# A change to a kernel

A Trainium2 kernel in raw Bass. Each change is traced through the code before it is run; then its result is given, and at the end why.

## The inputs

From the reference program:

~~~python
kernel_name = 'mk_xattn_seq_d2_seqx_r4_7daf2f'
~~~

The reference program's inputs, by name, type and shape:

~~~text
x: float32 [8, 256, 512]
ctx_2048: float32 [8, 256, 512]
mask_1x1xSxS2_fc1: float32 [1, 1, 256, 256]
mask_Bx1xSxS2_ff1: float32 [8, 1, 256, 256]
mask_Bx1x2048_bf1: bool [8, 1, 512]
L0_xattn_ln1_s: float32 [512]
L0_xattn_ln1_b: float32 [512]
L0_xattn_w_qkv: float32 [512, 1536]
L0_xattn_b_qkv: float32 [1536]
L0_xattn_w_ao: float32 [512, 512]
L0_xattn_b_ao: float32 [512]
L0_xattn_ln2_s: float32 [512]
L0_xattn_ln2_b: float32 [512]
L0_xattn_w_q: float32 [512, 512]
L0_xattn_b_q: float32 [512]
L0_xattn_w_kv: float32 [512, 1024]
L0_xattn_b_kv: float32 [1024]
L0_xattn_w_co: float32 [512, 512]
L0_xattn_b_co: float32 [512]
L0_xattn_ln3_s: float32 [512]
L0_xattn_ln3_b: float32 [512]
L0_xattn_w1: float32 [512, 2048]
L0_xattn_b1: float32 [2048]
L0_xattn_w2: float32 [2048, 512]
L0_xattn_b2: float32 [512]
L1_xattn_Wq: float32 [256, 256]
L1_xattn_bq: float32 [256]
L1_xattn_Wk: float32 [256, 256]
L1_xattn_bk: float32 [256]
L1_xattn_Wv: float32 [256, 256]
L1_xattn_bv: float32 [256]
~~~

## The kernel

This version passes the check below. Parts that the changes do not touch are left out, as marked.

~~~python
import concourse.bass as bass
from concourse import mybir
from contextlib import ExitStack
F32 = mybir.dt.float32
F32R = mybir.dt.float32r
U8 = mybir.dt.uint8
ALU = mybir.AluOpType
ACT = mybir.ActivationFunctionType
AX = mybir.AxisListType
P = 128
B, S, H = 8, 256, 512
NT = S // P
KT = H // P
NH, HD = 16, 32
HPG = P // HD
F = 4 * H
EPS = 1e-5
DMA = 16
# ... lines 19 to 31 left out
def counted_to(engine, value):
    return value if isinstance(value, int) else engine.to_reg(value)
# ... lines 34 to 43 left out
def attention(nc, take_sem, x_in, x_mid, x_out, context, masks, w_qkv, w_out, bias_qk, bias_v, bias_o,
              ln_s, ln_b):
    name = "attn"
    G = 2 * B
    NQK = 8
    PAIRS = NH // 2
    GROUPS = NH // HPG
# ... lines 51 to 54 left out
    NS = 4
    self = Section()
    with ExitStack() as ctx:
        sb = SbufMap(nc, name)
        def pb(n, shape):
            return ctx.enter_context(nc.psum_tensor(f"{name}_{n}", shape, F32))
        def sem(n):
            return take_sem(f"{name}_{n}")
        w_raw = sb("w_raw", [P, KT, 3 * H])
        w_lo = sb("w_lo", [P, KT, 3 * H], F32R, at=sb.where["w_raw"])
        wo_raw = sb("wo_raw", [P, KT, H])
        wo_lo = sb("wo_lo", [P, KT, H], F32R, at=sb.where["wo_raw"])
        w_hi = sb("w_hi", [P, KT, 3 * H], F32R)
        wo_hi = sb("wo_hi", [P, KT, H], F32R)
        bqk = [sb(f"bqk{i}", [P, NQK]) for i in range(2)]
# ... lines 70 to 73 left out
        ident = sb("ident", [P, P])
# ... lines 75 to 85 left out
        qk_hi = sb("qk_hi", [P, NQK, S], F32R)
        qk_lo = sb("qk_lo", [P, NQK, S], F32R)
        q_stack = sb("q_stack", [P, NH, S], F32R)
        k_stack = sb("k_stack", [P, NH, S], F32R)
        v = sb("v", [P, 2, NT, H])
        mask_raw = sb("mask_raw", [P, NT, S])
        mask_mul = sb("mask_mul", [P, NT, S])
# ... lines 93 to 113 stand in the diff
        w_hi_made, w_lo_made = sem("w_hi_made"), sem("w_lo_made")
        ident_made = sem("ident_made")
        x_loaded, res_loaded, stored = sem("x_loaded"), sem("res_loaded"), sem("stored")
        c_loaded, c_turned = sem("c_loaded"), sem("c_turned")
        c_copied, c_hi_made, c_lo_made = sem("c_copied"), sem("c_hi_made"), sem("c_lo_made")
# ... lines 119 to 123 left out
        qk_summed, qk_hi_made, qk_lo_made = sem("qk_summed"), sem("qk_hi_made"), sem("qk_lo_made")
        stacked = [sem(f"stacked{i}") for i in range(2)]
        k_stacked = [sem(f"k_stacked{i}") for i in range(2)]
# ... lines 127 to 135 stand in the diff
            src = w_qkv[a][:, c * H:c * H + H] if c < 3 else w_out[a]
            return src.rearrange("(k p) n -> p k n", p=P)
        def w_part(qkv, o, c):
# ... lines 139 to 153 left out
    def sync(sp, mlp):
        def load_x(g, kind):
            src = x_mid[g - B] if kind else x_in[g]
            sp.dma_start(x_ln[:, :, :], rows(src)).then_inc(x_loaded, DMA)
        def load_res(g, kind):
            src = x_mid[g - B] if kind else x_in[g]
            sp.dma_start(x_res[:, :, :], rows(src)).then_inc(res_loaded, DMA)
# ... lines 161 to 169 left out
        def stack(half, g):
# ... lines 171 to 173 left out
            sp.wait_ge(qk_lo_made, n_qk_lo_made)
# ... lines 175 to 180 left out
        for c in range(4):
            sp.dma_start(w_part(w_raw, wo_raw, c), w_src(0, c)).then_inc(w_loaded[0][c], DMA)
            if c == 0:
                sp.dma_start(bqk[0][:, :], bias_qk[0]).then_inc(bqk_loaded, DMA)
            if c == 2:
                sp.dma_start(bv_row[:, :], bias_v[0].broadcast_to([P, H])).then_inc(rows_loaded[0], DMA)
                sp.dma_start(bo_row[:, :], bias_o[0].broadcast_to([P, H])).then_inc(rows_loaded[0], DMA)
# ... lines 188 to 191 left out
        for half in range(2):
            sp.wait_ge(qk_lo_made, 4 * half + 2)
# ... lines 194 to 196 left out
        sp.dma_start(bqk[1][:, :], bias_qk[1]).then_inc(bqk_loaded, DMA)
        def step(g, kinds, first=False, last=False, more=True):
            if more:
                if kinds[2]:
                    if kinds[1]:
                        sp.wait_ge(c_turned, 2 * (g + 2 - B))
                    load_c(g + 2)
                if kinds[1]:
                    sp.wait_ge(c_lo_made, g + 2 - B)
                else:
                    sp.wait_ge(y_lo_made, g + 2)
                load_x(g + 2, kinds[2])
            if not last:
                stack(0, g + 1)
            if not first:
                store(g - 1, (int(g > B) if isinstance(g, int) else kinds[0]))
                sp.wait_ge(stored, DMA * g)
                load_res(g, kinds[0])
            if not last:
                stack(1, g + 1)
                if more and kinds[2]:
                    sp.wait_ge(mask_made, g + 3 - B)
                    load_mask(masks[1][g + 2 - B])
        step(0, (0, 0, 0), first=True)
# ... lines 221 to 231 left out
        sp.wait_ge(scored, PAIRS * G)
# ... lines 233 to 235 left out
        sp.wait_ge(o_summed, NT * G)
# ... lines 237 to 241 left out
    def gpsimd(pool, mlp):
        nc.gpsimd.memset(ident[:, :], 0.0).then_inc(ident_made, 1)
# ... lines 244 to 248 left out
        def make_rstd(g):
            n_mv_made = counted_to(pool, NT * g + NT)
            n_z_made = counted_to(pool, NT * g)
            pool.wait_ge(ident_made, 1)
            pool.wait_ge(mv_made, n_mv_made)
            if not isinstance(g, int) or g > 0:
                pool.wait_ge(z_made, n_z_made)
            nc.gpsimd.tensor_scalar(rstd[:, :], mean_var[:, :, 1], 1.0, EPS, ALU.mult, ALU.add
                                    ).then_inc(var_made, 1)
            pool.wait_ge(var_made, g + 1)
            nc.gpsimd.tensor_tensor(rstd[:, :], rstd[:, :], neg_half[:, :], ALU.pow
                                    ).then_inc(rstd_made, 1)
        def round_y(g, first=False):
            n_y_made = counted_to(pool, KT * g + KT)
            n_v_summed = counted_to(pool, NT * g)
            pool.wait_ge(ident_made, 1)
            pool.wait_ge(y_made, n_y_made)
            if not first:
                pool.wait_ge(v_summed, n_v_summed)
            nc.gpsimd.tensor_scalar(y_hi[:, :, :], y[:, :, :], 1.0, 0.0, ALU.mult, ALU.add
                                    ).then_inc(y_hi_made, 1)
        def round_c(g):
            n_c_copied = counted_to(pool, 2 * (g - B) + 2)
            n_v_summed = counted_to(pool, NT * g)
            pool.wait_ge(ident_made, 1)
            pool.wait_ge(c_copied, n_c_copied)
            pool.wait_ge(v_summed, n_v_summed)
            nc.gpsimd.tensor_scalar(c_hi[:, :, :], y[:, :, :], 1.0, 0.0, ALU.mult, ALU.add
                                    ).then_inc(c_hi_made, 1)
        def bias_res(g):
            pool.wait_ge(res_loaded, DMA * g + DMA)
# ... lines 280 to 294 stand in the diff
            elif c == 2:
                pool.wait_ge(v_summed, NT * B)
            else:
                pool.wait_ge(o_summed, NT * B)
            nc.gpsimd.dma_start(w_part(w_raw, wo_raw, c), w_src(1, c)).then_inc(w_loaded[1][c], DMA)
        def load_rows():
            pool.wait_ge(v_made, NT * B)
            nc.gpsimd.dma_start(bv_row[:, :], bias_v[1].broadcast_to([P, H])).then_inc(rows_loaded[1], DMA)
            pool.wait_ge(res_biased, B)
            nc.gpsimd.dma_start(bo_row[:, :], bias_o[1].broadcast_to([P, H])).then_inc(rows_loaded[1], DMA)
        make_rstd(0)
        round_y(0, True)
        pool.wait_ge(qk_lo_made, 4)
        stack_half(nc.gpsimd, 0, 1, k_stacked[0])
        make_rstd(1)
        pool.wait_ge(rows_loaded[0], 2 * DMA)
        bias_res(0)
# ... lines 312 to 346 stand in the diff
        mlp.load_w(nc.gpsimd, 2)
# ... lines 348 to 358 stand in the diff
            nc.scalar.activation(w_part(w_hi, wo_hi, c), w_part(w_raw, wo_raw, c), ACT.Copy
                                 ).then_inc(w_hi_made, 1)
        def scale_y(g, kind):
            for k in range(KT):
                if k == 0:
                    act.wait_ge(turned, 2 * g + 2)
                nc.scalar.activation(y[:, k, :], ps_p4[:, k, :], ACT.Identity,
                                     bias=lnb[kind][:, k:k + 1], scale=lns[kind][:, k:k + 1]
                                     ).then_inc(y_made, 1)
        def copy_c(g):
            act.wait_ge(y_lo_made, g + 1)
            for i in range(2):
                act.wait_ge(c_turned, 2 * (g - B) + i + 1)
                nc.scalar.activation(y[:, 2 * i:2 * i + 2, :], ps_p4[:, 2 * i:2 * i + 2, :],
                                     ACT.Copy).then_inc(c_copied, 1)
        def round_qk(g, c, a, first=False):
# ... lines 375 to 396 stand in the diff
            if u % 2 == 0 and not (first and grp < 2):
                act.wait_ge(pv_summed, GROUPS * g + grp - 1)
# ... lines 399 to 409 stand in the diff
        round_w(0, 1)
        act.wait_ge(bqk_loaded, DMA)
        round_qk(0, 0, 0, True)
        round_w(0, 2)
        for c in range(1, 4):
# ... lines 415 to 421 stand in the diff
                if u >= 2:
                    copy_probs(g, u - 2, first)
                elif not first:
# ... lines 425 to 433 stand in the diff
                    copy_c(g + 1)
                if reload and u < 3:
                    round_w(1, u)
                if u in QK_SLOTS[:3] and not last:
                    round_qk(g + 1, QK_SLOTS.index(u), next_a)
                if last and u == 1:
# ... lines 440 to 461 stand in the diff
            nc.vector.tensor_tensor(w_part(w_lo, wo_lo, c), w_part(w_raw, wo_raw, c),
                                    w_part(w_hi, wo_hi, c).bitcast(F32), ALU.subtract
                                    ).then_inc(w_lo_made, 1)
        def norm_stats(g):
# ... lines 466 to 468 left out
            for j in range(NT):
                n_stats_made = counted_to(dve, NT * g + j + 1)
# ... lines 471 to 485 left out
            nc.vector.tensor_tensor(c_lo[:, :, :], y[:, :, :], c_hi[:, :, :].bitcast(F32),
                                    ALU.subtract).then_inc(c_lo_made, 1)
        def split_qk(g, c, a):
# ... lines 489 to 498 stand in the diff
            if not first:
                dve.wait_ge(pv_summed, GROUPS * (g - 1))
            for j in range(NT):
                dve.wait_ge(v_summed, NT * g + j + 1)
                nc.vector.tensor_tensor(v[:, par, j, :], ps_p[:, j, :], bv_row[:, :], ALU.add
                                        ).then_inc(v_made, 1)
        def make_mask(n, scored_before):
            dve.wait_ge(mask_loaded, DMA * n + DMA)
            if scored_before is not None:
                dve.wait_ge(masked, 4 * PAIRS * scored_before)
            nc.vector.tensor_scalar(mask_mul[:, :, :], mask_raw[:, :, :], HD ** -0.5, None,
                                    ALU.mult).then_inc(mask_mul_made, 1)
            nc.vector.tensor_scalar(mask_add[:, :, :], mask_raw[:, :, :], 10000.0, -10000.0,
                                    ALU.mult, ALU.add).then_inc(mask_made, 1)
        def mask_scores(g, u, first=False, a=0):
# ... lines 514 to 517 left out
            dve.wait_ge(scored, PAIRS * g + u + 1)
            if not (first and u < NS):
                dve.wait_ge(probs_turned, 2 * (PAIRS * g + u - NS + 1))
            s = u % NS
            nc.vector.tensor_tensor(
                sc[:, s, :, :, :].rearrange("p h t k -> p h (t k)"),
                ps_s[:, :, :, :].rearrange("p h t k -> p h (t k)"),
                mask_mul[:, :, :].rearrange("p t k -> p (t k)").unsqueeze(1)
                .to_broadcast([P, 2, NT * S]), ALU.mult).then_inc(multiplied, 1)
            n_multiplied = counted_to(dve, PAIRS * g + u + 1)
            dve.wait_ge(ident_made, 1)
            dve.wait_ge(multiplied, n_multiplied)
            for i in range(4):
                h, t = i // 2, i % 2
                nc.vector.tensor_tensor_reduce(
# ... lines 533 to 558 stand in the diff
            for j in range(NT):
                dve.wait_ge(o_summed, NT * g + j + 1)
                nc.vector.tensor_tensor(x_res[:, j, :], ps_p[:, j, :], x_res[:, j, :], ALU.add
# ... lines 562 to 574 left out
        dve.wait_ge(rows_loaded[0], 2 * DMA)
        bias_v_rows(0, 0, True)
        make_mask(0, None)
        split_w(0, 3)
# ... lines 579 to 604 stand in the diff
                    norm_stats(g + 2)
                if u == 5 and not first:
                    add_res(g - 1)
                if more and u == 6:
# ... lines 609 to 613 left out
                if isinstance(g, int) and g == G - 2 and u == 5:
# ... lines 615 to 619 left out
        step(0, 0, 0, 0, first=True)
        step(1, 1, 0, 0, second=True)
# ... lines 622 to 626 left out
        step(B - 1, 1, 0, 1, reload=True)
        step(B, 0, 1, 1)
        split_w(1, 3)
        step(B + 1, 1, 1, 1)
        with dve.Fori(B // 2 + 1, B - 1) as i:
            step(2 * i, 0, 1, 1)
# ... lines 633 to 643 stand in the diff
    def tensor(pe, mlp):
        def passes(out, lhs, rhs, l_slice, r_slice, steps, done):
            n = 0
            for k in range(steps):
                for a, w in ((0, 0), (1, 0), (0, 1)):
                    ins = nc.tensor.matmul(out, l_slice(lhs[a], k), r_slice(rhs[w], k),
                                           start=(n == 0), stop=(n == 3 * steps - 1))
                    n += 1
            ins.then_inc(done, 1)
        def turn(src, done):
            for i in range(2):
                for k in (2 * i, 2 * i + 1):
                    for j in range(NT):
                        ins = nc.tensor.transpose(ps_p4[:, k, j * P:j * P + P],
                                                  src[:, j, k * P:k * P + P], ident[:, :])
                ins.then_inc(done, 1)
        def turn_x(g, first=False):
# ... lines 661 to 670 left out
        def project_qk(g, c, a, after_o=None):
            kind, tiles = CHUNKS[c]
            src = (c_hi, c_lo) if a and kind else (y_hi, y_lo)
            if c < 2:
# ... lines 675 to 705 stand in the diff
                pe.wait_ge(stacked[u // 4], stacked_by(g))
                if first:
                    pe.wait_ge(k_stacked[u // 4], DMA * HALF_DMAS)
            if not (first and u == 0):
                pe.wait_ge(multiplied, PAIRS * g + u)
            for h in range(2):
                for t in range(NT):
                    ins = nc.tensor.matmul(ps_s[:, h, t, :],
                                           q_stack[0:3 * HD, 2 * u + h, t * P:t * P + P],
# ... lines 715 to 721 stand in the diff
                for k in range(NT):
                    for t in range(NT):
                        ins = nc.tensor.transpose(ps_t[:, h, k, t * P:t * P + P],
                                                  sc[:, u % NS, h, t, k * P:k * P + P],
# ... lines 726 to 744 stand in the diff
                        ps_c[HD * h:HD * h + HD, 0:S],
                        v[:, par, k, (HPG * grp + h) * HD:(HPG * grp + h) * HD + HD],
                        probs_t[:, grp % 2, h, k, :], start=(k == 0), stop=(k == NT - 1))
            ins.then_inc(pv_summed, 1)
# ... lines 749 to 752 left out
        def step(g, par, next_a, o_a, first=False, last=False):
            for u in range(PAIRS):
# ... lines 755 to 770 left out
                if u == 2 and next_a and not last:
                    turn_c(g + 1)
                if u == 5 and not first:
                    if last:
# ... lines 775 to 781 stand in the diff
                project_v(g + 1, next_a)
        step(0, 0, 0, 0, first=True)
        with pe.Fori(0, (B - 2) // 2) as i:
# ... lines 785 to 788 left out
        with pe.Fori(B // 2, B - 1) as i:
# ... lines 790 to 792 left out
        turn_probs(G - 1, PAIRS - 2)
        weigh_v(G - 1, GROUPS - 2, 1)
        pe.wait_ge(multiplied, PAIRS * G)
        mlp.hidden(pe, 0, 0, 0)
        turn_probs(G - 1, PAIRS - 1)
        mlp.hidden(pe, 0, 1, 0)
# ... lines 799 to 805 stand in the diff
    self.ident, self.neg_half, self.ident_made = ident, neg_half, ident_made
# ... lines 807 to 813 stand in the diff
    name = "mlp"
    MT = F // P
    M = MT // 2
    LAG = 2
    RING = 4
    NCONST = 3
    WCHUNKS = 8
# ... lines 821 to 824 left out
    with ExitStack() as ctx:
        sb = SbufMap(nc, name, attn.end)
        def pb(n, shape):
            return ctx.enter_context(nc.psum_tensor(f"{name}_{n}", shape, F32))
        def sem(n):
            return take_sem(f"{name}_{n}")
# ... lines 831 to 835 left out
        w_lo = [sb(f"w_lo{c}", [P, KT, H], F32R, at=lo_at[c]) for c in range(WCHUNKS)]
        w_hi = [sb(f"w_hi{c}", [P, KT, H], F32R, at=hi_at[c]) for c in range(WCHUNKS)]
# ... lines 838 to 852 left out
        ident, neg_half = attn.ident, attn.neg_half
# ... lines 854 to 872 left out
    def load_x(sp, b):
        if isinstance(b, int) and b == 0:
            sp.wait_ge(attn.c_turned, 2 * B)
# ... lines 876 to 878 left out
    def load_res(sp, b):
        if isinstance(b, int) and b == 0:
            sp.wait_ge(attn.pv_summed, attn.groups * attn.steps)
        sp.dma_start(x_res[:, :, :], x_in[b].rearrange("(j p) d -> p j d", p=P)).then_inc(res_loaded, DMA)
    def load_w(engine, c):
        src = w1[:, c * H:c * H + H] if c < 4 else w2[(c - 4) * H:(c - 3) * H, :]
        engine.dma_start(w_raw[c][:, :, :], src.rearrange("(k p) n -> p k n", p=P)).then_inc(w_loaded[c], DMA)
# ... lines 886 to 888 left out
    def sync(sp):
        sp.wait_ge(attn.v_made, NT * attn.steps)
        sp.dma_start(b2_row[:, :], b2.broadcast_to([P, H])).then_inc(b2_loaded, DMA)
        def step(b, first=False, last=False):
            if not first:
                store(sp, b - 1)
                sp.wait_ge(stored, DMA * b)
                load_res(sp, b)
            if not last:
                load_x(sp, b + 2)
        step(0, first=True)
# ... lines 900 to 905 left out
    def make_rstd(pool, b):
        n_mv_made = counted_to(pool, NT * b + NT)
        n_z_made = counted_to(pool, NT * b)
        pool.wait_ge(ident_made, 1)
        pool.wait_ge(mv_made, n_mv_made)
        if not (isinstance(b, int) and b == 0):
            pool.wait_ge(z_made, n_z_made)
        nc.gpsimd.tensor_scalar(rstd[:, :], mean_var[:, :, 1], 1.0, EPS, ALU.mult, ALU.add).then_inc(var_made, 1)
        pool.wait_ge(var_made, b + 1)
        nc.gpsimd.tensor_tensor(rstd[:, :], rstd[:, :], neg_half[:, :], ALU.pow).then_inc(rstd_made, 1)
    def round_y(pool, b, par, early=False):
        n_y_made = counted_to(pool, KT * b + KT)
        n_h_summed = counted_to(pool, M * (b - 1))
        pool.wait_ge(ident_made, 1)
        pool.wait_ge(y_made, n_y_made)
        if isinstance(b, int) and b < 2:
            pool.wait_ge(attn.v_summed, NT * attn.steps)
        else:
            pool.wait_ge(h_summed, n_h_summed)
        nc.gpsimd.tensor_scalar(y_hi[par][:, :, :], y[:, :, :], 1.0, 0.0, ALU.mult, ALU.add
                                ).then_inc(y_hi_made, 1)
    def round_g(pool, b, m):
# ... lines 928 to 931 left out
        if isinstance(b, int) and b == 0 and m < RING:
            pool.wait_ge(attn.scored, attn.pairs * attn.steps)
# ... lines 934 to 937 left out
    def gpsimd(pool):
        def step(b, par, first=False, last=False):
            for m in range(M):
                if not (first and m == 0):
                    round_g(pool, b, m)
                if m == 2:
                    pool.wait_ge(res_loaded, DMA * b + DMA)
                    if first:
                        pool.wait_ge(b2_loaded, DMA)
                    nc.gpsimd.tensor_tensor(x_res[:, :, :], x_res[:, :, :],
                                            b2_row[:, :].unsqueeze(1).to_broadcast([P, NT, H]),
                                            ALU.add).then_inc(res_biased, 1)
                if m == 3 and not last:
                    make_rstd(pool, b + 1)
                if m == 6 and not last:
                    round_y(pool, b + 1, 1 - par)
        step(0, 0, first=True)
# ... lines 955 to 958 left out
    def round_w(act, c):
        act.wait_ge(w_loaded[c], DMA)
        if c == 4:
            act.wait_ge(attn.probs_turned, 2 * (attn.pairs * attn.steps - 2))
        if c == 5:
            act.wait_ge(attn.probs_turned, 2 * attn.pairs * attn.steps)
        if c == 6:
            act.wait_ge(attn.pv_summed, attn.groups * attn.steps)
        nc.scalar.activation(w_hi[c][:, :, :], w_raw[c][:, :, :], ACT.Copy).then_inc(w_hi_made, 1)
    def scale_y(act, b):
        if isinstance(b, int) and b == 0:
            act.wait_ge(consts_loaded, DMA * NCONST)
            act.wait_ge(attn.c_lo_made, B)
# ... lines 972 to 978 left out
    def gelus(act, b, m):
        act.wait_ge(h_summed, M * b + m + 1)
        if isinstance(b, int) and b == 0 and m < 2:
            act.wait_ge(attn.pv_summed, attn.groups * (attn.steps - 1))
# ... lines 983 to 988 left out
        def step(b, first=False, last=False):
            for m in range(M):
                if not (first and m == 0):
                    gelus(act, b, m)
                if first and m < 4:
                    round_w(act, 4 + m)
                if m == 5 and not last:
                    scale_y(act, b + 1)
        step(0, first=True)
# ... lines 998 to 1013 left out
    def normalise(dve, b):
        dve.wait_ge(rstd_made, b + 1)
        for j in range(NT):
            nc.vector.tensor_scalar(x_ln[:, j, :], x_ln[:, j, :], mean_var[:, j, 0:1], rstd[:, j:j + 1],
                                    ALU.subtract, ALU.mult).then_inc(z_made, 1)
# ... lines 1019 to 1033 left out
        def step(b, par, first=False, last=False):
            for m in range(M):
                if not (first and m < 2):
                    split_g(dve, b, m)
                if first and 1 <= m < 4:
                    split_w(dve, 4 + m)
                if m == 1 and not first:
                    add_res(dve, b - 1, 1 - par)
                if m == 2 and not last:
                    norm_stats(dve, b + 1)
                if m == 4 and not last:
                    normalise(dve, b + 1)
                if m == 6 and not last:
                    split_y(dve, b + 1, 1 - par)
        step(0, 0, first=True)
# ... lines 1049 to 1053 left out
    def turn_x(pe, b):
        pe.wait_ge(z_made, NT * b + NT)
        for i in range(2):
            for k in (2 * i, 2 * i + 1):
                for j in range(NT):
                    ins = nc.tensor.transpose(ps_x[:, k, j * P:j * P + P],
                                              x_ln[:, j, k * P:k * P + P], ident[:, :])
            ins.then_inc(turned, 1)
    def hidden(pe, b, m, par):
        first = isinstance(b, int) and b == 0
# ... lines 1064 to 1070 left out
        for i in range(2):
            col = (2 * (m % 2) + i) * P
            n = 0
            for k in range(KT):
                for w, a in ((w_hi, y_hi), (w_lo, y_hi), (w_hi, y_lo)):
                    ins = nc.tensor.matmul(ps_h[:, m % 2, i, :], w[c][:, k, col:col + P], a[par][:, k, :],
                                           start=(n == 0), stop=(n == 3 * KT - 1))
                    n += 1
        ins.then_inc(h_summed, 1)
    def output(pe, b, m, par, early=False):
# ... lines 1081 to 1083 left out
        for j in range(NT):
            n = 0
            for i in range(2):
                c, k = 4 + (2 * m + i) // KT, (2 * m + i) % KT
                for a, w in ((g_hi, w_hi), (g_lo, w_hi), (g_hi, w_lo)):
                    ins = nc.tensor.matmul(ps_o[:, par, j, :], a[:, m % RING, i, j * P:j * P + P],
# ... lines 1090 to 1092 left out
        ins.then_inc(o_added, 1)
    def tensor(pe):
        def step(b, par, first=False, second=False, last=False):
            for m in range(M):
                if not (first and m < 3):
                    hidden(pe, b, m, par)
                if m >= LAG:
                    if first and m % 2 == 0:
                        pe.wait_ge(w_lo_made, 5 + (m - LAG) // 2)
                    output(pe, b, m - LAG, par, first or second)
                elif not first:
                    output(pe, b - 1, m + M - LAG, 1 - par)
                if m == 4 and not last:
                    pe.wait_ge(y_made, KT * b + KT)
                    if first:
# ... lines 1108 to 1115 stand in the diff
        with pe.Fori(1, (B - 2) // 2) as i:
            step(2 * i, 0)
            step(2 * i + 1, 1)
# ... lines 1119 to 1122 left out
    self.load_constants, self.load_x, self.load_res, self.load_w = load_constants, load_x, load_res, load_w
    self.make_rstd, self.round_y, self.round_g = make_rstd, round_y, round_g
# ... lines 1125 to 1130 left out
def style_phase(nc, x_in, context, keep, out, wq, wk, wv, b_stack, minus_lo, bv):
    name = "style"
    C, T = S, H
    CT = C // P
    TB = T // P
    D = C // NH
    HT = P // D
    NB = NH // 2
    GROUPS = NH // 4
    HG = 2 * GROUPS
    STEPS = 16
    LAG = 6
    K_SCORE, K_MAX = 3 * D + 1, 3 * D + 3
    PAIRS = 2 * STEPS
# ... lines 1145 to 1173 left out
    with ExitStack() as ctx:
        sems = []
        def sb(n, shape, dtype=F32):
            return ctx.enter_context(nc.sbuf_tensor(f"{name}_{n}", shape, dtype))
        def pb(n, shape):
            return ctx.enter_context(nc.psum_tensor(f"{name}_{n}", shape, F32))
        def sem(n):
            sems.append(nc.alloc_semaphore(f"{name}_{n}"))
            return sems[-1]
        qk_rows = nc.dram_tensor(f"{name}_qk_rows", [2, 2, P, 3, T], F32).ap()
        max_rows = nc.dram_tensor(f"{name}_max_rows", [2, 2 * HT, T], F32).ap()
        w_hi = sb("w_hi", [P, 2, CT, C], F32R)
        w_lo = sb("w_lo", [P, 2, CT, C], F32R)
# ... lines 1187 to 1190 left out
        ident = sb("ident", [P, P])
# ... lines 1192 to 1197 left out
        qk_hi = sb("qk_hi", [P, 2, T], F32R)
        qk_lo = sb("qk_lo", [P, 2, T], F32R)
# ... lines 1200 to 1240 left out
        qk_hi_made = sem("qk_hi_made")
# ... lines 1242 to 1247 left out
        rescored, exped, weighed = sem("rescored"), sem("exped"), sem("weighed")
# ... lines 1249 to 1262 left out
        with nc.Block() as block:
# ... lines 1264 to 1411 left out
            def _(pool):
                nc.gpsimd.memset(ones_row[:, :], 1.0).then_inc(ones_made, 1)
                nc.gpsimd.memset(ones[:, :], 1.0).then_inc(ones_made, 1)
                nc.gpsimd.memset(ident[:, :], 0.0).then_inc(ident_made, 1)
# ... lines 1416 to 1420 left out
                def round_xc(b, first=False):
# ... lines 1422 to 1427 left out
                    for i in range(2):
                        nc.gpsimd.tensor_scalar(xc_hi[:, i, :, :], xc[:, i, :, :], 1.0, 0.0,
                                                ALU.mult, ALU.add).then_inc(xc_hi_made, 1)
# ... lines 1431 to 1478 left out
                def step(b, par, first=False, second=False, tail=0):
                    if not first:
                        keep_x(b - 1, second)
                        instance_stats(b - 1)
                        put_together(b - 1, 1 - par)
                    if tail < 2:
                        square_v(b + 1, 1 - par)
                    if tail < 1:
                        round_xc(b + 2)
# ... lines 1488 to 1500 left out
            def _(act):
# ... lines 1502 to 1530 left out
                def sums(b, first=False):
# ... lines 1532 to 1771 left out
            def _(pe):
# ... lines 1773 to 1776 left out
                def project(b, key):
# ... lines 1778 to 1781 left out
                    steps = [(w, a, k) for k in range(CT)
                             for w, a in ((w_hi, xc_hi), (w_lo, xc_hi), (w_hi, xc_lo))]
                    for m, (w, a, k) in enumerate(steps):
                        ins = nc.tensor.matmul(ps_a[:, half_of(b, key), 0, :],
# ... lines 1786 to 1788 left out
                def project_v(b, key):
                    i = int(key[1])
                    wait_half(b, key)
                    for tile in range(2):
                        m = 0
                        col = (2 * i + tile) * P
                        for k in range(CT):
                            for a, w in ((xc_hi, wv_hi), (xc_lo, wv_hi), (xc_hi, wv_lo)):
                                ins = nc.tensor.matmul(
# ... lines 1798 to 1802 left out
                def score_pair(b, par, s, i):
# ... lines 1804 to 1812 left out
                    for e in range(2):
                        ins = nc.tensor.matmul(ps_a[:, half_of(b, key), e, :],
# ... lines 1815 to 1818 left out
                def turn_max(b, s):
# ... lines 1820 to 1822 left out
                    for i in range(TB):
                        ins = nc.tensor.transpose(
# ... lines 1825 to 1827 left out
                def rescore_pair(b, par, s, i, first=False):
                    hg, m = s // 2, s % 2
                    j, col = 2 * (hg // 2) + m, (2 * (hg % 2) + i) * P
# ... lines 1831 to 1898 left out
def program(nc, x, context, mask1, mask2, keep, ln1_s, ln1_b, w_qkv1, b_qk1, b_v1, w_o1, b_o1,
            ln2_s, ln2_b, w_qkv2, b_qk2, b_v2, w_o2, b_o2, ln3_s, ln3_b, w1, b1, w2, b2,
            wq, wk, wv, b_stack, minus_lo, bv, out):
    x1, x2, x3 = (nc.dram_tensor(n, [B, S, H], F32).ap() for n in ("x1", "x2", "x3"))
    sems = Semaphores(nc)
    attn = attention(nc, sems, x, x1, x2, context, (mask1, mask2), (w_qkv1, w_qkv2), (w_o1, w_o2),
                     (b_qk1, b_qk2), (b_v1, b_v2), (b_o1, b_o2), (ln1_s, ln2_s), (ln1_b, ln2_b))
    mlp = mlp_section(nc, sems, attn, x2, x3, w1, w2, b1, b2, ln3_s, ln3_b)
# ... lines 1907 to 1981 left out
~~~

## The check

Each version is built for the chip and then run in the instruction-level simulator with its race detector on. The run must end, and the outputs must be finite and agree with the reference within bounds. A version can fail by a data race, a semaphore race, a deadlock, NaN or inf, wrong values, a read of memory that it has not written, or a refusal by the build. The simulator fills memory that was never written with NaN and refuses most reads of bytes that still belong to an earlier tile.

## Change 1, to the kernel above

~~~diff
--- before.py
+++ after.py
@@ -93,21 +93,20 @@
         mask_add = sb("mask_add", [P, NT, S])
         sc = sb("sc", [P, NS, 2, NT, S])
         neg_max = sb("neg_max", [P, NS, 2, NT])
-        sums = sb("sums", [P, 2, NT, HPG])
-        recip = sb("recip", [P, 2, NT, HPG])
-        recip_b = sb("recip_b", [P, NT, HPG, HD])
+        sums = sb("sums", [P, NS, 2, NT])
+        recip = sb("recip", [P, NS, 2, NT])
         probs_t = sb("probs_t", [P, 2, HPG, NT, S])
-        recip_t = sb("recip_t", [P, S])
-        cx = sb("cx", [P, GROUPS, S])
-        cx_hi = sb("cx_hi", [P, GROUPS, S], F32R)
-        cx_lo = sb("cx_lo", [P, GROUPS, S], F32R)
+        cx_hi = sb("cx_hi", [P, 2, GROUPS, S], F32R)
+        cx_lo = sb("cx_lo", [P, 2, GROUPS, S], F32R)
         y = x_ln[:, :, :].rearrange("p j d -> p (j d)").rearrange("p (k s) -> p k s", k=KT)
         ps_s = pb("ps_s", [P, 2, NT, S])
         ps_t = pb("ps_t", [P, 2, NT, S])
-        ps_r = pb("ps_r", [P, 2 * S])
+        ps_q = pb("ps_q", [P, 2, S])
         ps_c = pb("ps_c", [P, 2 * S])
         ps_p = pb("ps_p", [P, 2, H])
         ps_p4 = ps_p[:, :, :].rearrange("p b (k s) -> p (b k) s", k=2)
+        def qk_tile(c, i):
+            return ps_q[:, i, :] if c in (0, 3) else ps_p4[:, 2 * (c - 1) + i, :]
         ln_loaded, bqk_loaded = sem("ln_loaded"), sem("bqk_loaded")
         rows_loaded = [sem(f"rows_loaded{i}") for i in range(2)]
         w_loaded = [[sem(f"w_loaded{a}{i}") for i in range(4)] for a in range(2)]
@@ -127,9 +126,8 @@
         v_summed, v_made = sem("v_summed"), sem("v_made")
         scored, multiplied, masked = sem("scored"), sem("multiplied"), sem("masked")
         exped, probs_turned, probs_made = sem("exped"), sem("probs_turned"), sem("probs_made")
-        recip_made, recip_spread = sem("recip_made"), sem("recip_spread")
-        recip_turned, recip_copied = sem("recip_turned"), sem("recip_copied")
-        pv_summed, cx_made = sem("pv_summed"), sem("cx_made")
+        recip_made, normed = sem("recip_made"), sem("normed")
+        pv_summed = sem("pv_summed")
         cx_hi_made, cx_lo_made = sem("cx_hi_made"), sem("cx_lo_made")
         o_summed, res_biased, x_made = sem("o_summed"), sem("res_biased"), sem("x_made")
         def w_src(a, c):
@@ -280,15 +278,15 @@
             nc.gpsimd.tensor_tensor(x_res[:, :, :], x_res[:, :, :],
                                     bo_row[:, :].unsqueeze(1).to_broadcast([P, NT, H]),
                                     ALU.add).then_inc(res_biased, 1)
-        def round_cx(g, first=False):
-            n_cx_made = counted_to(pool, GROUPS * g + GROUPS)
-            n_o_summed = counted_to(pool, NT * g)
+        def norm_probs(g, u):
+            n_recip_made = counted_to(pool, PAIRS * g + u + 1)
             pool.wait_ge(ident_made, 1)
-            pool.wait_ge(cx_made, n_cx_made)
-            if not first:
-                pool.wait_ge(o_summed, n_o_summed)
-            nc.gpsimd.tensor_scalar(cx_hi[:, :, :], cx[:, :, :], 1.0, 0.0, ALU.mult, ALU.add
-                                    ).then_inc(cx_hi_made, 1)
+            pool.wait_ge(recip_made, n_recip_made)
+            for i in range(4):
+                h, t = i // 2, i % 2
+                ins = nc.gpsimd.tensor_scalar(sc[:, u % NS, h, t, :], sc[:, u % NS, h, t, :],
+                                              recip[:, u % NS, h, t:t + 1], 0.0, ALU.mult, ALU.add)
+            ins.then_inc(normed, 1)
         def load_w(c):
             if c < 2:
                 pool.wait_ge(qk_summed, NQK * (B - 1) + 6 + 2 * c)
@@ -312,35 +310,43 @@
         pool.wait_ge(qk_lo_made, 8)
         stack_half(nc.gpsimd, 1, 1, k_stacked[1])
         def step(g, cross_next=False, first=False, last=False, more=True):
-            if not last:
-                round_y(g + 1)
-                if cross_next:
+            for u in range(PAIRS):
+                if u > 0:
+                    norm_probs(g, u - 1)
+                elif not first:
+                    norm_probs(g - 1, PAIRS - 1)
+                if u == 1:
+                    if last:
+                        mlp.round_y(pool, 0, 0)
+                    else:
+                        round_y(g + 1)
+                if u == 3 and cross_next and not last:
                     round_c(g + 1)
-            if not first:
-                round_cx(g - 1, isinstance(g, int) and g == 1)
-            if isinstance(g, int) and g == B:
-                load_w(3)
-                pool.wait_ge(rows_loaded[1], 2 * DMA)
-            if more:
-                make_rstd(g + 2)
-            if not first:
-                bias_res(g)
+                if u == 6:
+                    if more:
+                        make_rstd(g + 2)
+                    elif not last:
+                        mlp.make_rstd(pool, 0)
+                    if isinstance(g, int) and g == B:
+                        load_w(3)
+                    if isinstance(g, int) and g == B - 2:
+                        load_w(0)
+                if u == 7 and not first:
+                    if isinstance(g, int) and g == B:
+                        pool.wait_ge(rows_loaded[1], 2 * DMA)
+                    bias_res(g)
         step(0, first=True)
-        step(1)
-        with pool.Fori(2, B - 1) as g:
+        with pool.Fori(1, B - 2) as g:
             step(g)
-        for c in range(3):
-            load_w(c)
+        step(B - 2)
+        load_w(1)
+        load_w(2)
         step(B - 1, True)
         load_rows()
         step(B, True)
         with pool.Fori(B + 1, G - 2) as g:
             step(g, True)
-        round_y(G - 1)
-        round_c(G - 1)
-        round_cx(G - 3)
-        mlp.make_rstd(pool, 0)
-        bias_res(G - 2)
+        step(G - 2, True, more=False)
         pool.wait_ge(v_summed, NT * G)
         mlp.load_w(nc.gpsimd, 0)
         mlp.load_w(nc.gpsimd, 1)
@@ -348,11 +354,9 @@
         pool.wait_ge(stacked[0], stacked_by(G - 1))
         pool.wait_ge(stacked[1], stacked_by(G - 1))
         mlp.load_w(nc.gpsimd, 3)
-        mlp.round_y(pool, 0, 0)
-        round_cx(G - 2)
-        bias_res(G - 1)
+        step(G - 1, True, last=True, more=False)
+        norm_probs(G - 1, PAIRS - 1)
         mlp.round_g(pool, 0, 0)
-        round_cx(G - 1)
     def scalar(act, mlp):
         def round_w(a, c):
             act.wait_ge(w_loaded[a][c], DMA)
@@ -375,22 +379,19 @@
             kind, tiles = CHUNKS[c]
             for i, t in enumerate(tiles):
                 n = 2 * c + i
-                act.wait_ge(qk_summed, NQK * g + n + 1)
+                act.wait_ge(qk_summed, NQK * g + 2 * c + 2)
                 if i == 0 and c % 2 == 0 and not first:
                     act.wait_ge(stacked[c // 2], stacked_by(g - 1))
                 col = 4 * kind + t
-                nc.scalar.activation(qk_hi[:, n, :], ps_p[:, i, 0:S], ACT.Identity,
+                nc.scalar.activation(qk_hi[:, n, :], qk_tile(c, i), ACT.Identity,
                                      bias=bqk[a][:, col:col + 1]).then_inc(qk_hi_made, 1)
         def exps(g, u, first=False):
-            if u % 2 == 0 and not (first and u < 4):
-                act.wait_ge(recip_made, GROUPS * g + u // 2 - 1)
             for i in range(4):
                 h, t = i // 2, i % 2
                 act.wait_ge(masked, 4 * (PAIRS * g + u) + i + 1)
-                col = 2 * (u % 2) + h
                 nc.scalar.activation(sc[:, u % NS, h, t, :], sc[:, u % NS, h, t, :], ACT.Exp,
                                      bias=neg_max[:, u % NS, h, t:t + 1], scale=-1.0,
-                                     accum_out=sums[:, (u // 2) % 2, t, col:col + 1]
+                                     accum_out=sums[:, u % NS, h, t:t + 1]
                                      ).then_inc(exped, 1)
         def copy_probs(g, u, first=False):
             grp = u // 2
@@ -399,11 +400,11 @@
             act.wait_ge(probs_turned, 2 * (PAIRS * g + u) + 2)
             nc.scalar.activation(probs_t[:, grp % 2, 2 * (u % 2):2 * (u % 2) + 2, :, :],
                                  ps_t[:, :, :, :], ACT.Copy).then_inc(probs_made, 1)
-        def copy_recip(g, grp):
-            act.wait_ge(recip_turned, GROUPS * g + grp + 1)
-            if not (isinstance(g, int) and g == 0 and grp == 0):
-                act.wait_ge(cx_made, GROUPS * g + grp)
-            nc.scalar.activation(recip_t[:, :], ps_r[:, 0:S], ACT.Copy).then_inc(recip_copied, 1)
+        def round_cx(g, grp, par):
+            act.wait_ge(pv_summed, GROUPS * g + grp + 1)
+            if grp == 0 and not (isinstance(g, int) and g < 2):
+                act.wait_ge(o_summed, NT * (g - 1))
+            nc.scalar.activation(cx_hi[:, par, grp, :], ps_c[:, 0:S], ACT.Copy).then_inc(cx_hi_made, 1)
         act.wait_ge(ln_loaded, 2 * DMA)
         round_w(0, 0)
         scale_y(0, 0)
@@ -415,7 +416,7 @@
             round_qk(0, c, 0, True)
         round_w(0, 3)
         act.wait_ge(w_lo_made, 4)
-        def step(g, a, next_a, first=False, last=False, reload=False):
+        def step(g, par, a, next_a, first=False, last=False, reload=False):
             for u in range(PAIRS):
                 if u == 7 and not last:
                     round_qk(g + 1, 3, next_a)
@@ -425,9 +426,9 @@
                     copy_probs(g - 1, PAIRS - 2 + u)
                 exps(g, u, first)
                 if u in (0, 2) and not first:
-                    copy_recip(g - 1, GROUPS - 2 + u // 2)
+                    round_cx(g - 1, GROUPS - 2 + u // 2, 1 - par)
                 if u in (4, 6):
-                    copy_recip(g, (u - 4) // 2)
+                    round_cx(g, (u - 4) // 2, par)
                 if u == 1 and not last:
                     scale_y(g + 1, next_a)
                 if u == 2 and next_a and not last:
@@ -440,22 +441,24 @@
                     mlp.scale_y(act, 0)
                 if last and 2 <= u < 6:
                     mlp.round_w(act, u - 2)
-        step(0, 0, 0, first=True)
-        with act.Fori(1, B - 1) as g:
-            step(g, 0, 0)
+        step(0, 0, 0, 0, first=True)
+        with act.Fori(0, (B - 2) // 2) as i:
+            step(2 * i + 1, 1, 0, 0)
+            step(2 * i + 2, 0, 0, 0)
         act.wait_ge(ln_loaded, 4 * DMA)
         act.wait_ge(bqk_loaded, 2 * DMA)
-        step(B - 1, 0, 1, reload=True)
-        step(B, 1, 1)
+        step(B - 1, 1, 0, 1, reload=True)
+        step(B, 0, 1, 1)
         round_w(1, 3)
-        with act.Fori(B + 1, G - 1) as g:
-            step(g, 1, 1)
-        step(G - 1, 1, 1, last=True)
+        with act.Fori(B // 2, B - 1) as i:
+            step(2 * i + 1, 1, 1, 1)
+            step(2 * i + 2, 0, 1, 1)
+        step(G - 1, 1, 1, 1, last=True)
         copy_probs(G - 1, PAIRS - 2)
-        copy_recip(G - 1, GROUPS - 2)
         mlp.gelus(act, 0, 0)
         copy_probs(G - 1, PAIRS - 1)
-        copy_recip(G - 1, GROUPS - 1)
+        round_cx(G - 1, GROUPS - 2, 1)
+        round_cx(G - 1, GROUPS - 1, 1)
     def vector(dve, mlp):
         def split_w(a, c):
             dve.wait_ge(w_hi_made, 4 * a + c + 1)
@@ -489,10 +492,10 @@
             kind, tiles = CHUNKS[c]
             for i, t in enumerate(tiles):
                 n = 2 * c + i
-                dve.wait_ge(qk_hi_made, NQK * g + n + 1)
+                dve.wait_ge(qk_hi_made, NQK * g + 2 * c + 2)
                 col = 4 * kind + t
                 nc.vector.scalar_tensor_tensor(
-                    out=qk_lo[:, n, :], in0=ps_p[:, i, 0:S], scalar=bqk[a][:, col:col + 1],
+                    out=qk_lo[:, n, :], in0=qk_tile(c, i), scalar=bqk[a][:, col:col + 1],
                     in1=qk_hi[:, n, :].bitcast(F32), op0=ALU.add, op1=ALU.subtract
                 ).then_inc(qk_lo_made, 1)
         def bias_v_rows(g, par, first=False):
@@ -533,26 +536,12 @@
                     out=sc[:, s, h, t, :], in0=sc[:, s, h, t, :], in1=mask_add[:, t, :],
                     scale=-1.0, scalar=3e38, op0=ALU.add, op1=ALU.min,
                     accum_out=neg_max[:, s, h, t:t + 1]).then_inc(masked, 1)
-        def recips(g, grp):
-            dve.wait_ge(exped, 4 * (PAIRS * g + 2 * grp + 2))
-            nc.vector.reciprocal(recip[:, grp % 2, :, :], sums[:, grp % 2, :, :]).then_inc(recip_made, 1)
-            dve.wait_ge(recip_made, GROUPS * g + grp + 1)
-            if not (isinstance(g, int) and g == 0 and grp == 0):
-                dve.wait_ge(recip_turned, GROUPS * g + grp)
-            nc.vector.tensor_copy(recip_b[:, :, :, :].rearrange("p t h d -> p (t h) d"),
-                                  recip[:, grp % 2, :, :].rearrange("p t h -> p (t h)")
-                                  .unsqueeze(2).to_broadcast([P, NT * HPG, HD])
-                                  ).then_inc(recip_spread, 1)
-        def scale_cx(g, grp, first=False):
-            if grp == 0 and not first:
-                dve.wait_ge(cx_lo_made, g)
-            dve.wait_ge(pv_summed, GROUPS * g + grp + 1)
-            dve.wait_ge(recip_copied, GROUPS * g + grp + 1)
-            nc.vector.tensor_tensor(cx[:, grp, :], ps_c[:, 0:S], recip_t[:, :], ALU.mult
-                                    ).then_inc(cx_made, 1)
-        def split_cx(g):
-            dve.wait_ge(cx_hi_made, g + 1)
-            nc.vector.tensor_tensor(cx_lo[:, :, :], cx[:, :, :], cx_hi[:, :, :].bitcast(F32),
+        def recips(g, u):
+            dve.wait_ge(exped, 4 * (PAIRS * g + u + 1))
+            nc.vector.reciprocal(recip[:, u % NS, :, :], sums[:, u % NS, :, :]).then_inc(recip_made, 1)
+        def split_cx(g, grp, par):
+            dve.wait_ge(cx_hi_made, GROUPS * g + grp + 1)
+            nc.vector.tensor_tensor(cx_lo[:, par, grp, :], ps_c[:, 0:S], cx_hi[:, par, grp, :].bitcast(F32),
                                     ALU.subtract).then_inc(cx_lo_made, 1)
         def add_res(g):
             dve.wait_ge(res_biased, g + 1)
@@ -579,26 +568,24 @@
         def step(g, par, a, next_a, first=False, last=False, more=True, second=False, reload=False):
             for u in range(PAIRS):
                 mask_scores(g, u, first, a)
+                if u > 0:
+                    recips(g, u - 1)
+                elif not first:
+                    recips(g - 1, PAIRS - 1)
                 if u == 0 and not first:
                     if isinstance(g, int) and g == B:
                         dve.wait_ge(rows_loaded[1], 2 * DMA)
                     bias_v_rows(g, par, second)
-                if u == 1 and not first:
-                    recips(g - 1, GROUPS - 1)
-                if u in (3, 5, 7):
-                    recips(g, (u - 3) // 2)
                 if u in (1, 3) and not first:
-                    scale_cx(g - 1, GROUPS - 2 + u // 2, False)
+                    split_cx(g - 1, GROUPS - 2 + u // 2, 1 - par)
                 if u in (5, 7):
-                    scale_cx(g, (u - 5) // 2, first)
+                    split_cx(g, (u - 5) // 2, par)
                 if u == 2 and not last:
                     split_y(g + 1)
                 if reload and u in (1, 2, 3):
                     split_w(1, u - 1)
                 if u == 3 and next_a and not last:
                     split_c(g + 1)
-                if u == 4 and not first:
-                    split_cx(g - 1)
                 if u in QK_SLOTS and not last:
                     split_qk(g + 1, QK_SLOTS.index(u), next_a)
                 if more and u == 5:
@@ -633,11 +620,10 @@
             step(2 * i + 1, 1, 1, 1)
         step(G - 2, 0, 1, 1, more=False)
         step(G - 1, 1, 1, 1, last=True, more=False)
-        scale_cx(G - 1, GROUPS - 2)
-        recips(G - 1, GROUPS - 1)
+        recips(G - 1, PAIRS - 1)
         mlp.split_g(dve, 0, 0)
-        scale_cx(G - 1, GROUPS - 1)
-        split_cx(G - 1)
+        split_cx(G - 1, GROUPS - 2, 1)
+        split_cx(G - 1, GROUPS - 1, 1)
         mlp.split_w(dve, 4)
         mlp.split_g(dve, 0, 1)
         add_res(G - 1)
@@ -675,31 +661,31 @@
                 pe.wait_ge(w_lo_made, 4 * a + kind + 1)
             if c == 0:
                 pe.wait_ge(y_lo_made, g + 1)
-                if a:
-                    pe.wait_ge(c_copied, 2 * (g - B) + 2)
+                if not (isinstance(g, int) and g == 0):
+                    pe.wait_ge(qk_lo_made, NQK * g)
+            if c == 3:
+                pe.wait_ge(qk_lo_made, NQK * g + 2)
             if c == 2 and after_o is not None:
                 pe.wait_ge(x_made, NT * after_o + NT)
             if c == 1 and a:
                 pe.wait_ge(c_lo_made, g + 1 - B)
             for i, t in enumerate(tiles):
-                if c > 0:
-                    pe.wait_ge(qk_lo_made, NQK * g + 2 * c - 1 + i)
                 col = (4 * kind + t) * P
-                passes(ps_p[:, i, 0:S], (w_hi, w_lo), src, lambda w, k: w[:, k, col:col + P],
+                passes(qk_tile(c, i), (w_hi, w_lo), src, lambda w, k: w[:, k, col:col + P],
                        lambda a, k: a[:, k, :], KT, qk_summed)
         def project_v(g, a):
             src = (c_hi, c_lo) if a else (y_hi, y_lo)
             pe.wait_ge(w_lo_made, 4 * a + 3)
             for j in range(NT):
-                pe.wait_ge(qk_lo_made, NQK * g + NQK - 1 + j)
+                pe.wait_ge(qk_lo_made, NQK * g + 4 + 2 * j)
                 passes(ps_p[:, j, :], src, (w_hi, w_lo), lambda a, k: a[:, k, j * P:j * P + P],
                        lambda w, k: w[:, k, 2 * H:3 * H], KT, v_summed)
-        def project_o(g, a):
+        def project_o(g, a, par):
             pe.wait_ge(w_lo_made, 4 * a + 4)
-            pe.wait_ge(cx_lo_made, g + 1)
+            pe.wait_ge(cx_lo_made, GROUPS * g + GROUPS)
             for j in range(NT):
                 passes(ps_p[:, j, :], (cx_hi, cx_lo), (wo_hi, wo_lo),
-                       lambda a, k: a[:, k, j * P:j * P + P], lambda w, k: w[:, k, :],
+                       lambda a, k: a[:, par, k, j * P:j * P + P], lambda w, k: w[:, k, :],
                        KT, o_summed)
         def scores(g, u, first=False):
             if u % 4 == 0:
@@ -715,7 +701,7 @@
                                            k_stack[0:3 * HD, 2 * u + h, :], start=True, stop=True)
             ins.then_inc(scored, 1)
         def turn_probs(g, u, first=False):
-            pe.wait_ge(exped, 4 * (PAIRS * g + u) + 4)
+            pe.wait_ge(normed, PAIRS * g + u + 1)
             if not (first and u == 0):
                 pe.wait_ge(probs_made, PAIRS * g + u)
             for h in range(2):
@@ -726,19 +712,11 @@
                                                   ident[:, :])
                 ins.then_inc(probs_turned, 1)
         def weigh_v(g, grp, par, first=False):
-            pe.wait_ge(recip_spread, GROUPS * g + grp + 1)
-            if not (first and grp == 0):
-                pe.wait_ge(recip_copied, GROUPS * g + grp)
-            for t in range(NT):
-                ins = nc.tensor.transpose(ps_r[:, t * P:t * P + P],
-                                          recip_b[:, t, :, :].rearrange("p h d -> p (h d)"),
-                                          ident[:, :])
-            ins.then_inc(recip_turned, 1)
             pe.wait_ge(probs_made, PAIRS * g + 2 * grp + 2)
             if grp == 0:
                 pe.wait_ge(v_made, NT * g + NT)
             if not (first and grp == 0):
-                pe.wait_ge(cx_made, GROUPS * g + grp)
+                pe.wait_ge(cx_lo_made, GROUPS * g + grp)
             for k in range(NT):
                 for h in range(HPG):
                     ins = nc.tensor.matmul(
@@ -775,7 +753,7 @@
                         pe.wait_ge(mlp.y_made, KT)
                     else:
                         pe.wait_ge(qk_lo_made, NQK * g + NQK + 4)
-                    project_o(g - 1, o_a)
+                    project_o(g - 1, o_a, 1 - par)
                 if u in QK_SLOTS[:3] and not last:
                     project_qk(g + 1, QK_SLOTS.index(u), next_a, None if first else g - 1)
             if not last:
@@ -799,7 +777,7 @@
         weigh_v(G - 1, GROUPS - 1, 1)
         mlp.hidden(pe, 0, 2, 0)
         pe.wait_ge(x_made, NT * (G - 1))
-        project_o(G - 1, 1)
+        project_o(G - 1, 1, 1)
     self.sync, self.gpsimd, self.scalar, self.vector, self.tensor = sync, gpsimd, scalar, vector, tensor
     self.steps, self.pairs, self.groups, self.nt, self.where = G, PAIRS, GROUPS, NT, sb.where
     self.end = sb.offset
@@ -807,7 +785,7 @@
     self.v_summed, self.v_made, self.c_turned, self.c_lo_made = v_summed, v_made, c_turned, c_lo_made
     self.stacked, self.all_stacked = stacked, stacked_by(G - 1)
     self.scored, self.multiplied, self.probs_turned = scored, multiplied, probs_turned
-    self.probs_made, self.recip_copied, self.cx_made = probs_made, recip_copied, cx_made
+    self.probs_made, self.qk_lo_made, self.cx_lo_made, self.nqk = probs_made, qk_lo_made, cx_lo_made, NQK
     self.pv_summed, self.o_summed, self.x_made, self.stored = pv_summed, o_summed, x_made, stored
     return self
 def mlp_section(nc, take_sem, attn, x_in, x_out, w1, w2, b1, b2, ln_s, ln_b):
@@ -1108,8 +1086,8 @@
                         pe.wait_ge(attn.x_made, NT * attn.steps)
                     turn_x(pe, b + 1)
         pe.wait_ge(attn.probs_made, attn.pairs * attn.steps)
-        pe.wait_ge(attn.recip_copied, attn.groups * attn.steps)
-        pe.wait_ge(attn.cx_made, attn.groups * attn.steps)
+        pe.wait_ge(attn.qk_lo_made, attn.nqk * attn.steps)
+        pe.wait_ge(attn.cx_lo_made, attn.groups * attn.steps)
         step(0, 0, first=True)
         pe.wait_ge(w_lo_made, WCHUNKS)
         step(1, 1, second=True)
~~~

### Trace

1. Inventory, in diff order.
- Buffers: `sums` and `recip` become [P,NS,2,NT]. `recip_b`, `recip_t` and `cx` go. `cx_hi` and `cx_lo` gain a parity axis. `ps_r` becomes `ps_q`, and `qk_tile` routes chunks 0 and 3 there and chunks 1 and 2 to `ps_p`.
- Semaphores: `normed` is added; the spread, turned, copied and `cx_made` ones go.
- Pool: `norm_probs` scales `sc` in place. `step` becomes a loop over u, and its calls are reordered.
- Scalar: `round_qk` waits for both tiles, `sums` is indexed per slot, `round_cx` reads `ps_c`, and the loops are unrolled by parity.
- Vector: `recips` runs per pair and `split_cx` per group.
- Tensor: new waits in `project_qk`, `project_v`, `project_o`, `turn_probs` and `weigh_v`; the recip transposes go.
- MLP: two handover waits are renamed.

2. Space. PSUM: `ps_s` 2 banks, `ps_t` 2, `ps_q` 2*256*4 = 2048 B = 1, `ps_c` 1, `ps_p` 2, total 8. SBUF: `sums` and `recip` stay at 64 B each. Removed: 1024+1024+4096 B. Added: 4096 B each for `cx_hi` and `cx_lo`. Net growth is 2048 B. Many allocations, the MLP's included, are left out, so no total can be formed. This stays a residual risk.

3. `ps_q`. Do Scalar and Vector meet in this one bank, or does PE write under them? Scalar waits for `NQK * g + 2 * c + 2`, so both tiles are summed; Vector waits for the same count of `qk_hi_made`, so both Scalar reads are over. For g=1, chunk 0 waits `qk_lo_made >= 8`, and chunk 3 waits `>= 10`, after chunk 0's two splits. The second tile's start flag clears bits over the bank but not data, as the Trainium skill's PSUM page says, and tile 0's sum is already complete. No collision remains.

4. `ps_p`. Chunk 1 maps to indices 0,1 (first bank), chunk 2 to 2,3 (second). Chunk 0 no longer waits for `c_copied`; is `turn_c` data overwritten? Chunk 0 writes `ps_q`, and chunk 1 waits `c_lo_made`, which follows `c_hi_made` and `c_copied`. `project_o` waits for the next group's four splits; chunk 2 waits `x_made`. `project_v` waits 8g+4 for j=0 (chunk 1 read) and 8g+6 for j=1 (chunk 2 read). Each bank's last reader is covered.

5. Slots of `sc`, `sums`, `recip`. Pair 4 reuses slot 0. `mask_scores(4)` waits `probs_turned >= 2`, so pair 0 is turned; PE had waited `normed >= 1`, Pool `recip_made >= 1`, Vector `exped >= 4`. Hence `exps(4)`, which waits for `masked`, cannot overwrite unread sums. `recips(4)` is issued after `mask_scores(5)`, which waits for pair 1 turned, so `recip` slot 0 is read out. The last, `recips(15,7)`, follows a wait that covers pair 3. Slots hold.

6. `norm_probs` increments only on the last of four Pool instructions. Could an earlier one be unfinished? Each Q7 core takes instructions in order, and the skill's GPSIMD page says completion needs all eight cores, so the fourth's completion implies the first three. The operands are SBUF fp32 with a [P,1] scalar, and each lane reads its own partition. Legal.

7. `cx` parity. `round_cx(g,0)` waits `o_summed >= 2*(g-1)`, so `project_o(g-2)`, last reader of that half, is done; for g=2 the count is 2. `cx_lo` inherits it through `cx_hi_made`. `ps_c`: Scalar reads after `pv_summed`, Vector after `cx_hi_made`, PE rewrites after `cx_lo_made >= 4g+grp`. Indices: Scalar runs 0, 1..6, 7, 8, 9..14, 15, with odd groups at parity 1. Final calls use parity 1 for group 15. Consistent.

8. Deadlock inside a Pool step. Pool u=1: `norm_probs(0)`, then `round_y(g+1)` needs `scale_y` of Scalar u=1; Vector's `split_y` is at u=2, after `recips(1)`, which needs only `exps(1)`. Pool u=3: `norm_probs(2)` needs `recips(2)`, placed before `split_c` in Vector u=3; no cycle. Pool u=6: `norm_probs(5)` needs `recips(5)`, in Vector u=6 right after `mask_scores(6)`, ahead of the rest of its u=6 work. Pool u=7: `bias_res(g)` needs `res_loaded`, through `add_res(g-1)` at Vector u=5, whose bias was added in the previous Pool step. Closed.

9. Reload. In `step(B-2)` at u=6, `load_w(0)` waits `qk_summed >= 62`, chunk 2 of group 7. That chunk's slot is the third of four increasing ones and so at most 6, assuming the omitted PE lines turn pair u-2 at u, as the tail calls indicate. It therefore needs no later norm than pair 4. `load_w(1)` (64) and `load_w(2)` (`v_summed` 16) need only norm 5 of that step. `load_w(3)` at step B, u=6, waits `o_summed >= 16`, from PE u=5. `load_rows` waits `res_biased >= 8`, met by steps through B-1. All come before their Scalar readers.

10. Tail. Pool step 14 makes the MLP's first rstd at u=6. Pool then waits `v_summed >= 32` and both stacks of group 15; these depend on norms up to pair 5 of group 14, already issued. Step 15 rounds the MLP's y at u=1 with its original waits kept. After it `norm_probs(15,7)` needs final `recips`, issued before Vector's `mlp.split_g`. Scalar: copy pair 6, gelu, copy pair 7, then both `round_cx`. PE's last `weigh_v` needs `probs_made` 128 and `cx_lo_made` 63, both reachable. Is `turn_probs(7)` held by the gelu? Its `probs_made` wait needs only pair 6's copy, which Scalar issues before the gelu, and its `normed` wait needs only `norm_probs(15,7)`, which needs no gelu, so no.

11. Handover. The MLP's reuse of the PSUM banks now waits `probs_made`, `qk_lo_made >= 128` and `cx_lo_made >= 64`: last reads of `ps_t`, `ps_q`, `ps_c`. The exported names match these. MLP overlays of SBUF are left out; for `sc`, `probs_turned` still follows every Pool access.

12. Weighing. No certain fault was found. Riskiest new access is Pool's in-place scaling of `sc`, closed by `pe.wait_ge(normed, PAIRS * g + u + 1)` and Vector's `probs_turned` wait. What remains is the omitted allocation total and omitted PE placement. The forecast is that it passes.

Verdict before the run: it passes the check (chance of passing: 81 in 100).

### Result

The version passed the check. It also gave the right result on a Trainium2 chip.

## Why change 1 passed

A near version failed with a data race:

~~~text
PsumBankConflict: PSUM bank conflict (core 0): Activation READ(attn_ps_q) and the earlier PE WRITE(attn_ps_q) both use PSUM bank 4, partitions 0-31, and nothing orders them: the earlier instruction is PE instruction #32 and engine Activation is only synchronized with PE instructions through #20.
Prior Instruction I-6012 :  PE Matmult out=[dt.float32@attn_ps_q_set+256:[[512, 128], [1, 256]]] in=[dt.float32r@attn_y_lo_71_set+768:[[1024, 128], [1, 256]], dt.float32r@attn_w_hi_53_set+4736:[[6144, 128], [1, 128]]] start_tensor_calc=False stop_tensor_calc=True tile_size=(128, 128) tile_position=(0, 0)  update:S[attn_qk_summed]++1
[cut]
~~~

From that version to this one:

~~~diff
--- before.py
+++ after.py
@@ -380,5 +380,5 @@
             for i, t in enumerate(tiles):
                 n = 2 * c + i
-                act.wait_ge(qk_summed, NQK * g + n + 1)
+                act.wait_ge(qk_summed, NQK * g + 2 * c + 2)
                 if i == 0 and c % 2 == 0 and not first:
                     act.wait_ge(stacked[c // 2], stacked_by(g - 1))
@@ -493,5 +493,5 @@
             for i, t in enumerate(tiles):
                 n = 2 * c + i
-                dve.wait_ge(qk_hi_made, NQK * g + n + 1)
+                dve.wait_ge(qk_hi_made, NQK * g + 2 * c + 2)
                 col = 4 * kind + t
                 nc.vector.scalar_tensor_tensor(
~~~

The easiest place to break was the new routing of chunks 0 and 3. `qk_tile` puts both tiles of such a chunk in `ps_q`, whose [P, 2, S] floats fill one 2 KiB bank, whereas `ps_p[:, i, 0:S]` gave each tile its own bank.

With `NQK * g + n + 1`, Scalar may read tile 0 once the first sum is counted, while PE still writes tile 1. The near version's message names this pair: an Activation READ of `attn_ps_q` against the PE WRITE at `attn_ps_q_set+256`, with Activation synchronized only through PE #20 while the write is #32. The gap of 12 equals one tile's 3 * `KT` matmuls.

`act.wait_ge(qk_summed, NQK * g + 2 * c + 2)` makes Scalar wait for both. `dve.wait_ge(qk_hi_made, NQK * g + 2 * c + 2)` likewise keeps Vector off tile 0 while Scalar reads tile 1. The message does not show that second pair, and restoring one wait alone was not run.

The deciding rule is bank-level ordering, from the message and the Trainium skill's PSUM page: two engines need ordering per bank and quadrant even at different columns. PE's return to the bank is ordered by `NQK * g` for chunk 0 and `NQK * g + 2` for chunk 3. The page calls such a collision an error on hardware. This version also gave the right result on a chip.

The trace in hindsight. The forecast was right. Step 3 decided it: it asked about Scalar, Vector and PE in the one `ps_q` bank and closed each pair with the right wait, including the 8 and 10 for g=1. One detail is false: step 9 ends with "All come before their Scalar readers", but the rows that `load_rows` brings in have no Scalar reader in the printed code. Vector reads `bv_row` in `bias_v_rows` and Pool reads `bo_row` in `bias_res`, each behind a wait for `rows_loaded[1]` at step B, so the conclusion is unchanged. The recounts hold: 2048 B net growth, 62, 64 and 16 for the weight reloads, 63 for the last `weigh_v`, and 128 and 64 at the handover. Step 2 left the SBUF total open; the pass settles that the kernel fits. Step 9 assumed the left-out PE lines turn pair u-2, and step 10's "norms up to pair 5 of group 14" rests on the same guess; the pass settles that no deadlock arises there, not the placement itself. Step 11 left the MLP overlays unseen; the checker found no fault in them.

To carry over. When a change moves two tiles from separate PSUM banks into one and they share a quadrant, check that each reader is ordered after the last earlier access to either tile by the other engines, since a per-tile count that was enough before may no longer order the bank.
